# A change to a kernel

A Trainium2 kernel in raw Bass. Each change is traced through the code before it is run; then its result is given, and at the end why.

## The inputs

From the reference program:

~~~python
kernel_name = 'mk_vit_tower_cls_d2_tok_img1024_r4_8c9fb9'
~~~

The reference program's inputs, by name, type and shape:

~~~text
x: float32 [64, 3, 96, 96]
cls_tok: float32 [1, 1, 256]
L0_tok_W: float32 [256, 768]
L0_tok_b: float32 [256]
L0_tok_cls_token: float32 [1, 1, 256]
L0_tok_pos_embedding: float32 [1, 37, 256]
L0_attn_Wq: float32 [256, 256]
L0_attn_Wk: float32 [256, 256]
L0_attn_Wv: float32 [256, 256]
L0_attn_Wo: float32 [256, 256]
L0_ffn_Wr: float32 [256, 8]
L0_ffn_br: float32 [8]
L0_ffn_W1: float32 [8, 256, 1024]
L0_ffn_b1: float32 [8, 1024]
L0_ffn_W2: float32 [8, 1024, 256]
L0_ffn_b2: float32 [8, 256]
L1_attn_Wq: float32 [256, 256]
L1_attn_Wk: float32 [256, 256]
L1_attn_Wv: float32 [256, 256]
L1_attn_Wgamma: float32 [256, 16]
L1_attn_Wf: float32 [256, 16]
L1_attn_Wg1: float32 [256, 16]
L1_attn_Wg2: float32 [16, 256]
L1_attn_Wo: float32 [256, 256]
L1_attn_norm_w: float32 [256]
L1_ffn_W1: float32 [1024, 256]
L1_ffn_b1: float32 [1024]
L1_ffn_W2: float32 [256, 1024]
L1_ffn_b2: float32 [256]
~~~

## The kernel

This version passes the check below. Parts that the changes do not touch are left out, as marked.

~~~python
from contextlib import ExitStack, contextmanager
from itertools import count
import numpy as np
import concourse.bass as bass
from concourse import mybir
F32 = mybir.dt.float32
F32R = mybir.dt.float32r
BF16 = mybir.dt.bfloat16
ALU = mybir.AluOpType
ACT = mybir.ActivationFunctionType
AX = mybir.AxisListType
P = 128
IMAGES = 64
# ... lines 14 to 27 left out
CHUNKS = 8
CB = IMAGES // CHUNKS
CT = CB * SEQ
CP = CB * PATCHES
IP = CB // 2
# ... lines 33 to 60 left out
def layer_norm_turn(nc, bank, RES, STD, MV, XN, XH, XL, ident, name, loads=(), splits=(),
                    prepare=None, pool_first=None, pool_work=None):
# ... lines 63 to 150 left out
        self.nc, self.bank, self.ident = nc, bank, ident
# ... lines 152 to 215 left out
def add_product_and_stats(nc, bank, RES, BN, MV, OH, OL, wh, wl, name, pool_work=None):
# ... lines 217 to 254 left out
        psum = whole.enter_context(nc.psum_tensor("bank", [P, 8, 512], F32))
        bank = [psum[:, i, :] for i in range(8)]
# ... lines 257 to 278 left out
def front_stage(nc, sb, bank, ins, RES, BN, MV, STD, XN, XH, XL, ident, identb, hmask, att):
    def tiles(c):
        return [t for t in range(TILES) if c * CT < (t + 1) * P <= (c + 1) * CT]
    with ExitStack() as ctx:
# ... lines 283 to 296 left out
        with stage(nc, *pieces, *rings, "table_in", "ident_in", "small_in", "att_in", "table_ready", "cls_ready",
# ... lines 298 to 330 left out
            def _(pe):
                def project(c, m):
                    if c >= 1:
                        pe.wait_ge(added, HALVES * (c - 1) + m + 1)
                    for k in range(KP):
                        if m == 0:
                            if c == 0:
                                pe.wait_ge(w_lo, k + 1)
                            pe.wait_ge(x_lo, KP * c + k + 1)
                        ms = slice(m * P, (m + 1) * P)
                        for n, (left, right) in enumerate(split_products(
                                wh[:, k, ms], wl[:, k, ms], XHI[c % 2][:, k, :], XLO[c % 2][:, k, :])):
                            mm = nc.tensor.matmul(bank[m][:, 0:CP], left, right,
                                                  start=(k == 0 and n == 0), stop=(k == KP - 1 and n == 2))
                    mm.then_inc(product, 1)
# ... lines 346 to 364 left out
                for c in range(CHUNKS + 2):
                    if c < CHUNKS:
                        project(c, 0)
                    for t in tiles(c - 1):
                        turn_tokens(c - 1, t)
                    if c < CHUNKS:
                        project(c, 1)
# ... lines 372 to 421 left out
            def _(dve):
# ... lines 423 to 428 left out
                def add_table(c, m):
                    dve.wait_ge(product, HALVES * c + m + 1)
                    tokens = ET[:, m, c * CT:(c + 1) * CT].rearrange("p (b s) -> p b s", b=CB)
                    nc.vector.tensor_tensor(tokens[:, :, 2:SEQ], bank[m][:, 0:CP].rearrange("p (b s) -> p b s", b=CB),
                                            spread(table[:, m, 2:SEQ], 1, CB), ALU.add).then_inc(added, 1)
# ... lines 434 to 500 left out
def attention_buffers(sb, ctx):
    b = dict(wh=sb(ctx, "att_wh", [P, 5, HALVES, D], F32R), wl=sb(ctx, "att_wl", [P, 5, HALVES, D], F32R),
             cos=sb(ctx, "cos", [P, SEQ]), sin=sb(ctx, "sin", [P, SEQ]), causal=sb(ctx, "causal", [P, SEQ], BF16),
             emask=sb(ctx, "in_pair", [P, 2]),
             SH=[sb(ctx, f"chunk_hi{i}", [P, HALVES, CB, PAD], F32R) for i in range(2)],
             SL=[sb(ctx, f"chunk_lo{i}", [P, HALVES, CB, PAD], F32R) for i in range(2)],
             QT=[sb(ctx, f"q_t{i}", [P, HALVES, CB, PAD]) for i in range(2)])
    b["zeroed"] = [t[:].bitcast(F32) for t in b["SH"] + b["SL"]] + [t[:] for t in b["QT"]]
    return b
def softmax_attention(nc, sb, psum, bank, xh_c, xl_c, ident, identb, b):
    with ExitStack() as ctx:
        b["RC"] = sb(ctx, "rope_cos", [P, 2, CB, SEQ])
        b["RS"] = sb(ctx, "rope_sin", [P, 2, CB, SEQ])
        b["KT"] = sb(ctx, "k_t", [P, HALVES, CB, SEQ])
        b["PR"] = sb(ctx, "probs", [P, 2, HEADS, PAD])
        b["VB"] = [sb(ctx, f"v_pairs{i}", [P, CB, PAIRS, 2 * HD]) for i in range(2)]
# ... lines 517 to 520 left out
        b["KX"] = [sb(ctx, f"k_in_pair{i}", [P, HALVES, CB, 2, SEQ]) for i in range(2)]
        attention_pipeline(nc, psum, bank, xh_c, xl_c, ident, identb, b["emask"], b)
def attention_pipeline(nc, psum, bank, xh_c, xl_c, ident, identb, emask, b):
# ... lines 524 to 535 left out
    with stage(nc, "in_hi", "in_lo", "proj", "roped_c", "roped_s", "roped", "k_wide_0", "k_wide_1",
               "v_proj", "v_out", "scores", "maxed", "shifted", "exped", "summed", "inverted",
               "normed", "p_turned", "p_out", "out_t", "out_hi", "out_lo", "zeroed") as (
            block, in_hi, in_lo, proj, roped_c, roped_s, roped, k_wide_0, k_wide_1,
            v_proj, v_out, scores, maxed, shifted, exped, summed, inverted,
            normed, p_turned, p_out, out_t, out_hi, out_lo, zeroed):
        @block.tensor
        def _(pe):
            def project(k, n):
                if n >= 2:
                    pe.wait_ge(roped_c if n % 2 == 0 else roped_s, IP * k + n // 2)
                elif k >= 1:
                    pe.wait_ge(v_out, 4 * (IP * k - 1 + n))
                tensor, m = jobs[n]
                passes = [x for h in range(HALVES) for x in split_products(
                    wh[:, tensor, h, m * P:(m + 1) * P], wl[:, tensor, h, m * P:(m + 1) * P],
                    xh_c[:, h, k, :], xl_c[:, h, k, :])]
                for i, (left, right) in enumerate(passes):
                    mm = nc.tensor.matmul(bank[6 + n % 2][:, 0:CT], left, right,
                                          start=(i == 0), stop=(i == len(passes) - 1))
                mm.then_inc(proj, 1)
            def values(k, p):
# ... lines 558 to 562 left out
                else:
                    pe.wait_ge(v_out, 4 * (IP * k + p - 1))
# ... lines 565 to 604 left out
            def attend(n):
                c, p = n // IP, n % IP
                if p == 0:
                    pe.wait_ge(v_out, 4 * IP * (c + 1))
# ... lines 609 to 617 left out
            def dense(k, d):
                if k >= CHUNKS:
                    return
                if d < JOBS:
                    project(k, d)
# ... lines 623 to 637 left out
        def _(dve):
            def low_in(k):
                if k >= 2:
                    dve.wait_ge(v_proj, IP * (k - 1))
                for m in range(HALVES):
                    nc.vector.tensor_copy(SL[k % 2][:, m, :, 0:SEQ], xl_c[:, m, k, :].bitcast(F32).rearrange(
                        "p (b s) -> p b s", b=CB)).then_inc(in_lo, 1)
            def rope(k, d):
# ... lines 646 to 652 left out
                nc.vector.tensor_tensor(part[:, r % 2], bank[6 + d % 2][:, 0:CT].rearrange("p (b s) -> p b s", b=CB),
                                        spread(angle[:, :], 1, CB), ALU.mult).then_inc(done, 1)
# ... lines 655 to 699 left out
        def _(act):
            def high_in(k):
                if k >= 2:
                    act.wait_ge(v_proj, IP * (k - 1))
                for m in range(HALVES):
                    nc.scalar.activation(SH[k % 2][:, m, :, 0:SEQ], xh_c[:, m, k, :].bitcast(F32).rearrange(
                        "p (b s) -> p b s", b=CB), ACT.Copy).then_inc(in_hi, 1)
# ... lines 707 to 724 left out
            def values_out(k, d):
# ... lines 726 to 731 left out
                for s in range(2):
                    v4 = bank[6 + p % 2][half(s), 0:D].rearrange("p (g e d) -> p g e d", e=2, d=HD)
                    for e in range(2):
                        nc.scalar.activation(VB[k % 2][half(e), 2 * p + s, :, e * HD:(e + 1) * HD],
                                             v4[:, :, e, :], ACT.Copy).then_inc(v_out, 1)
# ... lines 737 to 1134 left out
        after = sb(ctx, "after", [P, P], F32R)
# ... lines 1136 to 1205 left out
def output_tail(nc, bank, ins, RES, BN, MV, STD, XN, XH, XL, ident, identr, G1, wg2s, woh, wol,
# ... lines 1207 to 1213 left out
    with stage(nc, "f_loaded", "eps_set", "ones_set", "abs_sum", "f_sum", "scale", "cut", "is_up", "is_down", "tern",
# ... lines 1215 to 1249 left out
        def _(pe):
# ... lines 1251 to 1282 left out
            def project(t):
                pe.wait_ge(lo_1, t + 1)
                if t < 2:
                    pe.wait_ge(y_ready, LEAD + t)
                else:
                    pe.wait_ge(summed, t - 1)
                passes = [x for k in range(HALVES) for x in split_products(
                    XH[:, k, cols(t)], XL[:, k, cols(t)], woh[:, k, :], wol[:, k, :])]
                for n, (left, right) in enumerate(passes):
                    mm = nc.tensor.matmul(bank[6 + t % 2][:, 0:D], left, right,
                                          start=(n == 0), stop=(n == len(passes) - 1))
                mm.then_inc(product, 1)
# ... lines 1295 to 1367 left out
            for j in range(TILES + 3):
# ... lines 1369 to 1371 left out
                if 0 <= j - 1 < TILES:
                    project(j - 1)
# ... lines 1374 to 1547 left out
                measured(t)
            magnitude(0)
            measured(7)
            measured(8)
            gated_stats(LEAD - 1)
            gated_aggregate(LEAD - 2)
            gated_aggregate(LEAD - 1)
            inverses(0)
            for i in range(2):
                whole_out(i, 0)
                whole_out(i, 1)
            magnitude(1)
            for j in range(TILES + 5):
                if 0 <= j - 1 < TILES:
                    low_gated(j - 1)
                if j == 2:
                    for i in range(2):
                        low_out(i, 0)
                        low_out(i, 1)
                if j == 3:
                    scales()
                if 0 <= j - 3 < TILES:
                    inverse(j - 3)
                gated(j + LEAD)
                if 0 <= j - 4 < TILES:
                    low_sum(j - 4)
                if 0 <= j - 2 < TILES:
                    add(j - 2)
                gated_stats(j + LEAD)
                if 0 <= j - 2 < TILES:
                    sum_stats(j - 2)
                gated_aggregate(j + LEAD)
                if 0 <= j - 2 < TILES:
                    sum_aggregate(j - 2)
                if j in (6, 11):
                    inverses(1 if j == 6 else 2)
        @block.gpsimd
        def _(pool):
            pool.wait_ge(cut, 2)
            for i in range(2):
                for q in range(PARTS):
                    n, qs = i * PARTS + q, slice(q * D, (q + 1) * D)
                    if i:
                        pool.wait_ge(ternary, n - PARTS + 1)
                    nc.gpsimd.tensor_scalar(up[:, qs], flat[i][:, qs], S[:, 2, i:i + 1], None, ALU.is_gt).then_inc(ups, 1)
                    nc.gpsimd.tensor_scalar(down[:, qs], flat[i][:, qs], S[:, 3, i:i + 1], None,
                                            ALU.is_lt).then_inc(downs, 1)
                    pool.wait_ge(ups, n + 1)
                    pool.wait_ge(downs, n + 1)
                    nc.gpsimd.tensor_tensor(tern[i][:, qs], up[:, qs], down[:, qs], ALU.subtract).then_inc(ternary, 1)
VALUE_BANKS = (2, 3, 4, 5)
HALF = SEQ // 2
HB = 32
LANES = IP * HEADS
DECAYS = 4
KINDS = D + 2 * HEADS
T_BATCHES = (range(0, 8), range(8, 16), range(16, HALF))
def solve_buffers(sb, ctx):
    return {
        "PA1": sb(ctx, "qk_and_ak1", [P, IP, HEADS, 2, SEQ], side="right"),
        "VH1": sb(ctx, "values1", [P, IP, HEADS, HD], side="right"),
        "GZ": sb(ctx, "step_scale", [P, 3, IP, HEADS], side="right"),
        "RX": sb(ctx, "u1_then_rest", [P, LANES, HD], side="right"),
        "OW": sb(ctx, "out_whole", [P, 2, 2, HALVES, 2, SEQ], side="right"),
        "TS": sb(ctx, "inverse_t", [P, LANES * HALF + TAIL], side="right"),
    }
def delta_buffers(sb, ctx, XN, late):
    spare = XN[:].rearrange("p t d -> p (t d)")
    products = 2 * (HALF - 1) * (HALF - 1)
    return {
        **late,
        "PA": [sb(ctx, "qk_and_ak0", [P, IP, HEADS, 2, SEQ]), late["PA1"]],
        "VH": [sb(ctx, "values0", [P, IP, HEADS, HD]), late["VH1"], sb(ctx, "values2", [P, IP, HEADS, HD])],
        "QK": [sb(ctx, f"q_and_k{i}", [P, HALVES, CB, 2, SEQ]) for i in range(2)],
        "SH": sb(ctx, "dchunk_hi", [P, HALVES, CB, PAD], F32R),
        "SL": sb(ctx, "dchunk_lo", [P, HALVES, CB, PAD], F32R),
        "KQ": sb(ctx, "k_square_then_norm", [P, HALVES, CT]),
        "SQ": sb(ctx, "sig_qk", [P, 2, CT]),
        "KX": sb(ctx, "dk_in_pair", [P, HALVES, CB, 2, PAD]),
        "SV": sb(ctx, "sig_v", [P, IP, KINDS]),
        "LF": sb(ctx, "log_f_parts", [P, 2, IP, HEADS], F32R),
        "PD": spare[:, 0:products].rearrange("p (h c s) -> p h c s", h=2, c=HALF - 1),
        "LZ": spare[:, products:products + 4 * LANES].rearrange("p (n i g) -> p n i g", n=4, i=IP),
        "MS": sb(ctx, "decay_steps", [P, 2, 2, HPH, SEQ], F32R),
        "DS": sb(ctx, "decay", [P, DECAYS, HPH, SEQ]),
        "AS": sb(ctx, "a_rows", [P, 2, HALF, HALF]),
        "TT": sb(ctx, "inverse", [P, 2, HB, HALF]),
    }
def delta_layer(nc, psum, bank, buffers, stages):
    Q, K, O = range(3)
    (PA, VH, SH, SL, KQ, SQ, KX, SV, GZ, LF, RX, PD, LZ, MS, DS, AS, TT, OW, TS) = (buffers[n] for n in (
        "PA", "VH", "SH", "SL", "KQ", "SQ", "KX", "SV", "GZ", "LF", "RX", "PD", "LZ", "MS", "DS", "AS", "TT", "OW", "TS"))
    (wh, wl, wvfh, wvfl, same, after, here, free_row, emask, ident, XH, XL, xh_c, xl_c) = (buffers[n] for n in (
        "wh", "wl", "wvfh", "wvfl", "same", "after", "here", "free_row", "emask", "ident", "XH", "XL", "xh_c", "xl_c"))
    wgh, wgl, G1, wg2, wg2s = (buffers[n] for n in ("wgh", "wgl", "G1", "wg2", "wg2s"))
    NK = KQ
    spans = [slice(t, min(t + 512, TOKENS)) for t in range(0, TOKENS, 512)]
    jobs = ((K, 0), (K, 1), (Q, 0), (Q, 1))
    def lane_rows(z):
        return PA[z % 2].rearrange("p i g x t -> p (i g) x t")
    def lane_values(y):
# ... lines 1649 to 1658 left out
    def images(t):
        return t.rearrange("p (b s) -> p b s", b=CB)
# ... lines 1661 to 1670 left out
    with stage(nc, "dproj", "sig", "silu", "k_sq", "k_n2", "k_max", "k_log", "k_inv",
               "k_unit", "in_pair", "dv_proj", "dv_sig", "dv_out", "z_parts", "z_act", "lf_whole", "lf_hi", "lf_lo",
               "scale_ready", "steps_ready", "d_log", "d_exp",
               "dscores", "pa_ready", "a_in", "scale_in", "a_taken", "t_mult", "t_solved", "t_out", "t_back",
               "u1_done", "u1_back", "r_done", "r_scaled", "rx_ready", "u2_done", "u2_back", "in_hi",
               "in_lo", "do_done", "do_odd", "do_whole", "do_hi", "do_lo",
               "g1", "g1_out", "g1_again", "g1_lo", "wg2_hi", "wg2_lo", "masks", "zeroed") as (
            block, proj, sig, silu, k_sq, k_n2, k_max, k_log, k_inv,
            k_unit, in_pair, v_proj, v_sig, v_out, z_parts, z_act, lf_whole, lf_hi, lf_lo,
            scale_ready, steps_ready, d_log, d_exp,
            dscores, pa_ready, a_in, scale_in, a_taken, t_mult, t_solved, t_out, t_back,
            u1_done, u1_back, r_done, r_scaled, rx_ready, u2_done, u2_back, in_hi,
            in_lo, o_done, o_odd, o_whole, o_hi, o_lo,
            g1_ready, g1_out, g1_again, g1_lo, wg2_hi, wg2_lo, masks, zeroed):
        @block.tensor
        def _(pe):
            def part(c, nxt, z, y):
                first = nxt == 0
                def project(n):
                    if nxt is None:
                        return
                    if n == 0 and nxt >= 1:
                        pe.wait_ge(k_max, HALVES * nxt)
                    if n == 0 and z:
                        pe.wait_ge(t_back, 3 * z)
                    if n >= 2:
                        pe.wait_ge(silu, 4 * nxt + n - 1)
                    tensor, m = jobs[n]
                    passes = [x for k in range(HALVES) for x in split_products(
                        wh[:, tensor, k, m * P:(m + 1) * P], wl[:, tensor, k, m * P:(m + 1) * P],
                        xh_c[:, k, nxt, :], xl_c[:, k, nxt, :])]
                    for i, (left, right) in enumerate(passes):
                        mm = nc.tensor.matmul(bank[6 + n % 2][:, 0:CT], left, right,
                                              start=(i == 0), stop=(i == len(passes) - 1))
                    mm.then_inc(proj, 1)
                def key_norm(m):
                    if nxt is None:
                        return
                    pe.wait_ge(k_sq, HALVES * nxt + m + 1)
                    pe.wait_ge(silu, 4 * nxt + m + 3)
                    nc.tensor.matmul(bank[6 + m][:, 0:CT], same[:, :], KQ[:, m, :],
                                     start=True, stop=True).then_inc(k_n2, 1)
                def values(p):
                    if c is None:
                        return
                    if p == 0:
                        pe.wait_ge(in_hi, HALVES * (c + 1))
                        pe.wait_ge(in_lo, HALVES * (c + 1))
                        if c == 0:
                            pe.wait_ge(g1_lo, len(spans))
                        else:
                            pe.wait_ge(d_exp, CB * c)
                    passes = [x for k in range(HALVES) for x in split_products(
                        pair(SH, p, k), pair(SL, p, k), wvfh[:, k, :], wvfl[:, k, :])]
                    for i, (left, right) in enumerate(passes):
                        mm = nc.tensor.matmul(bank[VALUE_BANKS[p]][:, 0:KINDS], left, right,
                                              start=(i == 0), stop=(i == len(passes) - 1))
                    mm.then_inc(v_proj, 1)
                def decay(b):
                    if c is None:
                        return
                    pe.wait_ge(steps_ready, CB * c + b + 1)
                    if b >= 2:
                        pe.wait_ge(d_exp, CB * c + b - 1)
                    else:
                        pe.wait_ge(v_out, IP * c + b + 3)
                    for part in range(2):
                        mm = nc.tensor.matmul(bank[4 + b % 2][:, 0:CT], after[:, :],
                                              MS[:, b % 2, part].rearrange("p g t -> p (g t)"),
                                              start=(part == 0), stop=(part == 1))
                    mm.then_inc(d_log, 1)
                def score(p):
                    if c is None:
                        return
                    if p == 0:
                        pe.wait_ge(in_pair, 2 * HALVES * (c + 1))
                        pe.wait_ge(v_out, IP * c + 2)
                        if y is not None:
                            pe.wait_ge(o_whole, 4 * (y + 1))
                        elif z is not None:
                            pe.wait_ge(a_taken, z + 1)
                    else:
                        pe.wait_ge(pa_ready, 2 * CB * c + 4 * p)
                    for m in range(HALVES):
                        for e in range(2):
                            ts = slice((2 * m + e) * 2 * SEQ, (2 * m + e + 1) * 2 * SEQ)
                            for s in range(2):
                                for g in range(PPH):
                                    rows = slice(g * QUAD, (g + 1) * QUAD)
                                    mm = nc.tensor.matmul(psum[half(s), g, ts], KX[rows, m, 2 * p + s, e, :],
                                                          buffers["QK"][c % 2][rows, m, 2 * p + s].rearrange("p x t -> p (x t)"),
                                                          start=True, stop=True)
                    mm.then_inc(dscores, 1)
                def low_part(i):
                    if not first:
                        return
                    passes = [x for k in range(HALVES) for x in split_products(
                        wgh[:, k, :], wgl[:, k, :], XH[:, k, spans[i]], XL[:, k, spans[i]])]
                    for n, (left, right) in enumerate(passes):
                        mm = nc.tensor.matmul(bank[i][0:HD, 0:spans[i].stop - spans[i].start], left, right,
                                              start=(n == 0), stop=(n == len(passes) - 1))
                    mm.then_inc(g1_ready, 1)
                def a_rows():
                    if z is None:
                        return
                    pe.wait_ge(pa_ready, 2 * CB * (z + 1))
                    pe.wait_ge(scale_ready, z + 1)
                    for r in range(4):
                        nc.tensor.matmul(psum[half(r // 2), r % 2, 0:HALF],
                                         GZ[block_rows(r), z % 3].rearrange("p i g -> p (i g)"),
                                         ident[block_rows(r), r * HB:r * HB + HALF], start=True, stop=True)
                    for t in range(1, HALF):
                        for r in range(4):
                            s, h = r // 2, r % 2
                            mm = nc.tensor.matmul(psum[half(s), h, t * HALF:(t + 1) * HALF],
                                                  lane_rows(z)[block_rows(r), :, 1, HALF * h + t],
                                                  ident[block_rows(r), r * HB:r * HB + HALF], start=True, stop=True)
                    mm.then_inc(a_in, 1)
                def inverse_out(k):
                    if z is None:
                        return
                    pe.wait_ge(t_solved, (HALF - 1) * z + T_BATCHES[k][-1])
                    if k == 2:
                        pe.wait_ge(t_back, 3 * z + 1)
                    elif nxt is not None:
                        pe.wait_ge(k_max, HALVES * nxt + k + 1)
                    elif z >= 1:
# ... lines 1798 to 1802 left out
                                                  ident[half(s), half(s)], start=True, stop=True)
                    mm.then_inc(t_out, 1)
                def place(lane):
                    n = lane % (LANES // 2) * HD
                    return slice(n, n + HD)
                def first_half(j):
                    if y is None:
                        return
                    if j == 0:
                        pe.wait_ge(t_back, 3 * (y + 1))
                    if z is not None:
                        pe.wait_ge(a_taken, z + 1)
                    elif y >= 1:
                        pe.wait_ge(o_whole, 4 * y)
                    for lane in range(LANES)[lanes(j)]:
                        for s in range(2):
                            rows = block_rows(2 * s)
                            mm = nc.tensor.matmul(psum[PAD * s:PAD * s + HALF, j, place(lane)],
                                                  TS[rows, lane * HALF:(lane + 1) * HALF], lane_values(y)[rows, lane, :],
                                                  start=True, stop=True)
                    mm.then_inc(u1_done, 1)
                def remainder(j):
                    if y is None:
                        return
                    pe.wait_ge(u1_back, 2 * y + j + 1)
                    for lane in range(LANES)[lanes(j)]:
                        for s in range(2):
                            rows = block_rows(2 * s)
                            mm = nc.tensor.matmul(psum[PAD * s + HB:PAD * s + HB + HALF, j, place(lane)],
                                                  lane_rows(y)[rows, lane, 1, HALF:SEQ], RX[rows, lane, :],
                                                  start=True, stop=True)
                    mm.then_inc(r_done, 1)
                def second_half(j):
                    if y is None:
                        return
                    pe.wait_ge(rx_ready, 2 * y + j + 1)
                    for lane in range(LANES)[lanes(j)]:
                        for s in range(2):
                            rows = block_rows(2 * s + 1)
                            mm = nc.tensor.matmul(psum[PAD * s + HB:PAD * s + HB + HALF, j, place(lane)],
                                                  TS[rows, lane * HALF:(lane + 1) * HALF], RX[rows, lane, :],
                                                  start=True, stop=True)
                    mm.then_inc(u2_done, 1)
                def output(j):
                    if y is None:
                        return
                    pe.wait_ge(u2_back, 2 * y + j + 1)
                    if j == 0 and c is None and y >= 1:
                        pe.wait_ge(o_whole, 4 * y)
                    if j == 0 and c is not None:
                        pe.wait_ge(v_out, IP * c + 2)
                    for p in (2 * j, 2 * j + 1):
                        for m in range(HALVES):
                            for s in range(2):
                                for g in range(PPH):
                                    lane = p * HEADS + m * HPH + 2 * g
                                    mm = nc.tensor.matmul(
# ... lines 1860 to 1872 stand in the diff
                remainder(0)
                project(2)
                low_part(3)
                remainder(1)
                project(3)
                low_part(4)
                second_half(0)
                decay(0)
                second_half(1)
                decay(1)
                output(0)
                output(1)
                key_norm(0)
                key_norm(1)
                decay(2)
                score(0)
                decay(3)
                inverse_out(0)
                score(1)
                decay(4)
                decay(5)
                score(2)
                decay(6)
                decay(7)
                score(3)
                inverse_out(1)
                inverse_out(2)
            for k in range(stages):
                part(*roles(k))
        @block.scalar
        def _(act):
            def part(c, nxt, z, y):
                first = nxt == 0
                def forget_parts(p):
                    if c is None:
                        return
                    if p == 0 and c >= 1:
                        act.wait_ge(lf_whole, c)
                        act.wait_ge(scale_ready, c)
                    act.wait_ge(v_proj, IP * c + p + 1)
                    v = bank[VALUE_BANKS[p]][:, D:D + HEADS]
                    nc.scalar.activation(LZ[:, 0, p], v, ACT.Relu, scale=-1.0).then_inc(z_parts, 1)
                    nc.scalar.activation(LZ[:, 1, p], v, ACT.Abs).then_inc(z_parts, 1)
                def forget_logs():
                    if c is None:
                        return
                    act.wait_ge(z_parts, 2 * IP * (c + 1))
# ... lines 1920 to 1922 left out
                def sigmoid_values(p):
                    if c is None:
                        return
                    nc.scalar.activation(SV[:, p, :], bank[VALUE_BANKS[p]][:, 0:KINDS], ACT.Sigmoid).then_inc(v_sig, 1)
                def sigmoid(n):
                    if nxt is None:
                        return
                    act.wait_ge(proj, 4 * nxt + n + 1)
                    if 4 * nxt + n >= 2:
                        act.wait_ge(silu, 4 * nxt + n - 1)
                    nc.scalar.activation(SQ[:, n % 2], bank[6 + n % 2][:, 0:CT], ACT.Sigmoid).then_inc(sig, 1)
# ... lines 1934 to 1942 left out
                def decay(b):
                    if c is None:
                        return
                    act.wait_ge(d_log, CB * c + b + 1)
                    if CB * c + b >= DECAYS:
                        act.wait_ge(pa_ready, 2 * (CB * c + b - DECAYS + 1))
# ... lines 1949 to 1957 left out
                def inverse_back(k):
                    if z is None:
                        return
                    n = len(T_BATCHES[k])
                    act.wait_ge(t_out, 3 * z + k + 1)
                    nc.scalar.activation(
                        TS[:, 0:LANES * HALF].rearrange("p (l t) -> p t l", t=HALF)[:, T_BATCHES[k][0]:T_BATCHES[k][-1] + 1],
                        bank[6 + k % 2][:, 0:n * LANES].rearrange("p (t l) -> p t l", t=n), ACT.Copy).then_inc(t_back, 1)
                def first_back(j):
                    if y is None:
                        return
                    act.wait_ge(u1_done, 2 * y + j + 1)
                    nc.scalar.activation(RX[:, lanes(j), :], bank[j][:, :].rearrange("p (l d) -> p l d", d=HD),
                                         ACT.Copy).then_inc(u1_back, 1)
                def solution(j):
                    if y is None:
                        return
                    act.wait_ge(u2_done, 2 * y + j + 1)
                    nc.scalar.activation(solved(y)[:, j * LANES // 4:(j + 1) * LANES // 4, :],
                                         bank[j][:, :].rearrange("p (l d) -> p l d", d=2 * HD), ACT.Copy).then_inc(u2_back, 1)
                def padded(m):
                    if nxt is None:
                        return
                    if c is not None:
                        act.wait_ge(v_proj, IP * (c + 1))
                    if first:
                        act.wait_ge(zeroed, 4)
                    nc.scalar.activation(by_half(SH[:, m])[:, :, :, 0:HALF],
                                         by_half(images(xh_c[:, m, nxt, :].bitcast(F32))), ACT.Copy).then_inc(in_hi, 1)
                    nc.scalar.activation(by_half(SL[:, m])[:, :, :, 0:HALF],
                                         by_half(images(xl_c[:, m, nxt, :].bitcast(F32))), ACT.Copy).then_inc(in_lo, 1)
                def odd_out(j, s):
                    if y is None:
                        return
                    act.wait_ge(o_done, 2 * y + j + 1)
                    if j == 0 and s == 0 and y >= 1:
                        act.wait_ge(o_lo, 4 * y)
                    nc.scalar.activation(OW[:, j, s], own_and_other(j, s)[:, :, :, 1], ACT.Copy,
                                         scale=emask[:, 1:2]).then_inc(o_odd, 1)
                def high_out(j, s):
                    if y is None:
                        return
                    act.wait_ge(o_whole, 4 * y + 2 * j + s + 1)
                    nc.scalar.activation(out_view(xh_c, y, j, s), OW[:, j, s], ACT.Copy).then_inc(o_hi, 1)
                nc.scalar.preload_act_table_set("natural_log_exp_and_others")
                for p in range(IP):
# ... lines 2004 to 2017 stand in the diff
                sigmoid(3)
                for i in range(len(spans)):
                    low_high(i)
                nc.scalar.preload_act_table_set("natural_log_exp_and_others")
                solution(0)
                decay(0)
                solution(1)
                decay(1)
                for j in range(2):
                    odd_out(j, 0)
                    odd_out(j, 1)
                for j in range(2):
                    high_out(j, 0)
                    high_out(j, 1)
                inverse_norms()
                decay(2)
                decay(3)
                inverse_back(0)
                for b in range(4, CB):
                    decay(b)
                inverse_back(1)
                inverse_back(2)
            for k in range(stages):
                part(*roles(k))
        @block.vector
        def _(dve):
            def part(c, nxt, z, y):
                first = nxt == 0
                def a_out():
                    if z is None:
                        return
                    dve.wait_ge(a_in, z + 1)
                    if z == 0:
                        dve.wait_ge(zeroed, 8)
                    nc.vector.tensor_copy(AS[:, :, 0, :], psum[:, 0:2, 0:HALF]).then_inc(scale_in, 1)
                    dve.wait_ge(scale_in, z + 1)
                    nc.vector.tensor_tensor(AS[:, :, 1:HALF, :],
                                            psum[:, 0:2, HALF:HALF * HALF].rearrange("p h (t s) -> p h t s", s=HALF),
                                            spread(AS[:, :, 0, 1:HALF], 3, HALF), ALU.mult).then_inc(a_taken, 1)
                def inverse_row(t):
                    if z is None:
                        return
                    if t == 1:
                        dve.wait_ge(a_taken, z + 1)
                    else:
                        dve.wait_ge(t_solved, (HALF - 1) * z + t - 1)
# ... lines 2064 to 2067 left out
                def log_forget():
                    if c is None:
                        return
                    dve.wait_ge(z_act, 2 * (c + 1))
                    nc.vector.scalar_tensor_tensor(out=LZ[:, 3], in0=LZ[:, 0], scalar=-1.0, in1=LZ[:, 1],
                                                   op0=ALU.mult, op1=ALU.subtract).then_inc(lf_whole, 1)
                    dve.wait_ge(lf_whole, c + 1)
                    nc.vector.tensor_copy(LF[:, 0], LZ[:, 3]).then_inc(lf_hi, 1)
                    dve.wait_ge(lf_hi, c + 1)
                    nc.vector.tensor_tensor(LF[:, 1], LZ[:, 3], LF[:, 0].bitcast(F32), ALU.subtract).then_inc(lf_lo, 1)
# ... lines 2078 to 2092 left out
                def values_of(p):
                    if c is None:
                        return
                    dve.wait_ge(v_sig, IP * c + p + 1)
                    nc.vector.tensor_tensor(VH[c % 3][:, p].rearrange("p g d -> p (g d)"),
                                            bank[VALUE_BANKS[p]][:, 0:D], SV[:, p, 0:D], ALU.mult).then_inc(v_out, 1)
# ... lines 2099 to 2109 left out
                def weigh(b):
# ... lines 2111 to 2113 left out
                    dve.wait_ge(d_exp, CB * c + b + 1)
# ... lines 2115 to 2117 left out
                    for e in range(2):
                        n = 2 * m + e
                        nc.vector.tensor_tensor(
# ... lines 2121 to 2123 left out
                            ALU.mult).then_inc(pa_ready, 1)
# ... lines 2125 to 2128 left out
                    scale = GZ[:, y % 3].rearrange("p i g -> p (i g)")
                    nc.vector.tensor_tensor(RX[:, lanes(j), :], bank[j][:, :].rearrange("p (l d) -> p l d", d=HD),
                                            spread(scale[:, lanes(j)], 2, HD), ALU.mult).then_inc(r_scaled, 1)
                    dve.wait_ge(r_scaled, 2 * y + j + 1)
                    nc.vector.tensor_tensor(RX[:, lanes(j), :], RX[:, lanes(j), :], lane_values(y)[:, lanes(j), :],
                                            ALU.add).then_inc(rx_ready, 1)
                def whole_out(j, s):
                    if y is None:
                        return
                    dve.wait_ge(o_odd, 4 * y + 2 * j + s + 1)
                    nc.vector.scalar_tensor_tensor(
                        out=OW[:, j, s], in0=own_and_other(j, s)[:, :, :, 0], scalar=emask[:, 0:1], in1=OW[:, j, s],
                        op0=ALU.mult, op1=ALU.add).then_inc(o_whole, 1)
                def low_out(j, s):
                    if y is None:
                        return
                    dve.wait_ge(o_hi, 4 * y + 2 * j + s + 1)
                    nc.vector.tensor_tensor(out_view(xl_c, y, j, s), OW[:, j, s], out_view(xh_c, y, j, s).bitcast(F32),
                                            ALU.subtract).then_inc(o_lo, 1)
                def gate_parts():
                    if not first:
                        return
                    dve.wait_ge(wg2_hi, 1)
                    nc.vector.tensor_tensor(wg2s[GATE_PARTS[1], :], wg2[:, :],
                                            wg2s[GATE_PARTS[0], :].bitcast(F32), ALU.subtract).then_inc(wg2_lo, 1)
                    for i, ts in enumerate(spans):
                        dve.wait_ge(g1_out, i + 1)
                        nc.vector.tensor_tensor(G1[GATE_PARTS[2], ts], bank[i][0:HD, 0:ts.stop - ts.start],
                                                G1[GATE_PARTS[0], ts].bitcast(F32), ALU.subtract).then_inc(g1_lo, 1)
                def decay_masks():
                    if not first:
                        return
                    nc.vector.tensor_scalar(free_row[:, 2:3], free_row[:, 0:1], -1.0, None, ALU.mult).then_inc(masks, 1)
                    nc.vector.tensor_scalar(free_row[:, 3:4], free_row[:, 0:1], PAST, 1.0, ALU.mult,
                                            ALU.add).then_inc(masks, 1)
                    dve.wait_ge(zeroed, 1)
                    for s in range(2):
                        nc.vector.tensor_scalar(
                            after[half(s), half(s)].rearrange("p (h s) -> p h s", h=2)[:, :, 0:HALF],
                            here[half(s), :].rearrange("p (h s) -> p h s", h=2), -1.0, 1.0,
                            ALU.mult, ALU.add).then_inc(masks, 1)
                    dve.wait_ge(masks, 1)
                    for s in range(2):
                        nc.vector.tensor_scalar(
                            after[half(s), half(1 - s)].rearrange("p (h s) -> p h s", h=2)[:, :, 0:HALF],
                            here[half(s), :].rearrange("p (h s) -> p h s", h=2), 1.0, free_row[half(s), 2:3],
                            ALU.subtract, ALU.mult).then_inc(masks, 1)
# ... lines 2176 to 2193 stand in the diff
                with_values(1)
                silu_of(3)
                gate_parts()
                step_scale()
                for t in range(13, 17):
                    inverse_row(t)
                for j in range(2):
                    whole_out(j, 0)
                    whole_out(j, 1)
                bounded(0)
                bounded(1)
                for j in range(2):
                    low_out(j, 0)
                    low_out(j, 1)
                weigh(0)
                weigh(1)
                inverse_row(17)
                weigh(2)
                weigh(3)
                inverse_row(18)
                weigh(4)
                weigh(5)
                unit_key(0)
                unit_key(1)
                weigh(6)
                weigh(7)
            for k in range(stages):
                part(*roles(k))
        @block.gpsimd
        def _(pool):
            def part(c, nxt, z, y):
                first = nxt == 0
                def keys_in_pair(m, e):
                    if c is None:
                        return
                    if m == 0 and e == 0:
                        pool.wait_ge(k_unit, HALVES * (c + 1))
                        if c >= 1:
                            pool.wait_ge(dscores, IP * c)
                    nc.gpsimd.tensor_tensor(
                        by_half(KX[:, m, :, e, :])[:, :, :, 0:HALF], by_half(buffers["QK"][c % 2][:, m, :, 1, :]),
                        spread(spread(spread(emask[:, e], 1, CB), 2, 2), 3, HALF), ALU.mult).then_inc(in_pair, 1)
                def steps(b):
                    if c is None:
                        return
                    if b == 0:
                        pool.wait_ge(lf_lo, c + 1)
                    if b == 0 and c == 0:
                        pool.wait_ge(masks, 7)
                    if CB * c + b >= 2:
                        pool.wait_ge(d_log, CB * c + b - 1)
# ... lines 2245 to 2281 left out
                for b in range(2, CB):
# ... lines 2283 to 2442 left out
~~~

## The check

Each version is built for the chip and then run in the instruction-level simulator with its race detector on. The run must end, and the outputs must be finite and agree with the reference within bounds. A version can fail by a data race, a semaphore race, a deadlock, NaN or inf, wrong values, a read of memory that it has not written, or a refusal by the build. The simulator fills memory that was never written with NaN and refuses most reads of bytes that still belong to an earlier tile.

## Change 1, to the kernel above

~~~diff
--- before.py
+++ after.py
@@ -1860,13 +1860,13 @@
                                         own_and_other(j, s)[32 * g:32 * g + 32, m, p % 2], solved(y)[half(s), lane // 2, :],
                                         lane_rows(y)[half(s), lane:lane + 2, 0, :], start=True, stop=True)
                     mm.then_inc(o_done, 1)
-                a_rows()
                 for p in range(IP):
                     values(p)
+                a_rows()
                 low_part(0)
                 low_part(1)
+                project(0)
                 first_half(0)
-                project(0)
                 first_half(1)
                 project(1)
                 low_part(2)
@@ -2004,14 +2004,12 @@
                     forget_parts(p)
                 forget_logs()
                 nc.scalar.preload_act_table_set("sigmoid_and_others")
-                sigmoid_values(0)
-                sigmoid_values(1)
+                for p in range(IP):
+                    sigmoid_values(p)
+                sigmoid(0)
                 first_back(0)
-                sigmoid(0)
-                sigmoid_values(2)
                 first_back(1)
                 sigmoid(1)
-                sigmoid_values(3)
                 padded(0)
                 sigmoid(2)
                 padded(1)
@@ -2176,18 +2174,18 @@
                     dve.wait_ge(masks, 6)
                     nc.vector.tensor_scalar(here[:, :], here[:, :], free_row[:, 3:4], None, ALU.mult).then_inc(masks, 1)
                 decay_masks()
+                log_forget()
+                values_of(0)
                 a_out()
-                for t in range(1, 9):
+                values_of(1)
+                for t in range(1, 5):
                     inverse_row(t)
-                log_forget()
+                values_of(2)
+                values_of(3)
                 silu_of(0)
-                values_of(0)
-                values_of(1)
-                for t in range(9, 12):
+                for t in range(5, 12):
                     inverse_row(t)
                 silu_of(1)
-                values_of(2)
-                values_of(3)
                 with_values(0)
                 silu_of(2)
                 inverse_row(12)
~~~

### Trace

1. Hunks in order.
   - PE `part`: `a_rows()` (banks 0 and 1, waits `pa_ready`, `scale_ready`) moves behind `values(0..3)` (banks 2 to 5, `v_proj`). `project(0)` (bank 6) moves before `first_half(0)` (bank 0).
   - ACT: all four `sigmoid_values` (SV, `v_sig`) come first, and `sigmoid(0)` (SQ, bank 6) precedes `first_back(0)` (RX, bank 0).
   - DVE: `log_forget` and `values_of(0)` go before `a_out`. `values_of(1)` follows it, then rows 1 to 4, `values_of(2)` and `values_of(3)`, `silu_of(0)`, and rows 5 to 11.

2. Sizes. The inverse rows run to 18, so HALF = 19 and SEQ = 38. CB = 8 and IP = 4. `output` slices `32 * g:32 * g + 32` for `g in range(PPH)` over 128 rows, which gives PPH = 4. `score` writes `psum[half(s), g, ts]`, so it fills banks 0 to 3. This agrees with its wait at p = 0, `v_out >= IP * c + 2`, which frees value banks 2 and 3. `decay` uses banks 4 and 5 and waits for `v_out` of values 2 and 3.

3. Does the moved DVE work deadlock? `log_forget` waits `z_act`, which follows `z_parts`, then `v_proj`. PE now issues `values` before `a_rows`. `values` waits `in_hi` and `in_lo` (`padded`, the stage before), `d_exp >= CB * c` (the stage before) and, at c = 0, `g1_lo` (`gate_parts`, the stage before). `values_of(0)` needs `v_sig`, which ACT gives after the logs. After that `a_out` needs `a_in`, which needs only earlier stages' `pa_ready` and `scale_ready`. No cycle shows.

4. Does `project(0)` before `first_half(0)` deadlock? `project(0)` waits `k_max` and `t_back >= 3 * z`, both from earlier stages. `first_half` waits `a_taken`, set by `a_out`, which stands before `silu_of(0)`. `sigmoid(0)` waits for `proj`, already issued, and older `silu`. Closed.

5. Is LF overwritten while GPSIMD `steps` of the last chunk reads it? PE `decay(7)` waited `steps_ready >= CB * c + b + 1` for that chunk before the new `v_proj`, and `log_forget` descends from `v_proj`. Closed for these printed users.

6. Are banks 2 to 5 free when `values` writes them? Take the stage with c = 1, z = 0. Before the change, PE first ran `a_rows`: `pe.wait_ge(pa_ready, 2 * CB * (z + 1))`, that is 16. It is reached only when `weigh(0)` to `weigh(7)` of chunk 0 have ended. Now `values(0)` comes first, with `in_hi >= 4`, `in_lo >= 4` and `d_exp >= 8`.

7. Banks 4 and 5: the `decay` logs were read by ACT, and `d_exp >= 8` covers all eight. Closed. Banks 2 and 3: the last writer is `score(3)` of chunk 0, and its readers are the DVE `weigh` instructions, which raise `pa_ready`. Their input operand line is left out, but `score` itself waits `pa_ready >= 2 * CB * c + 4 * p` before overwriting the same banks, which shows that this count marks their release.

8. Does another wait cover `weigh(6)` and `weigh(7)`?
   - `score(3)` waits `pa_ready >= 12`: `weigh` 0 to 5 only.
   - ACT `decay(7)` waits `pa_ready >= 2 * (7 - DECAYS + 1)` = 8: `weigh` 0 to 3. So `d_exp >= 8` says nothing about 6 and 7; those wait for `d_exp` and run after it.
   - DVE ends a stage with `weigh(5)`, `unit_key(0)`, `unit_key(1)`, `weigh(6)`, `weigh(7)`; nothing earlier on that queue signals their end.
   - `inverse_out(1)` and `(2)` return at once in the stage with c = 0, since z is None. In later stages they wait `t_solved`, `t_back` and `k_max`; `t_solved` is complete at `inverse_row(18)`, before `weigh(4)`. The printed lines tie neither `t_back` nor `k_max` to `weigh(7)`.
   - `in_hi` and `in_lo` come from `padded`, earlier in ACT's stage and independent of those weighs.

9. The interval is real. `weigh(6)` depends on `score(3)`, whose results are issued just before the stage ends on PE. At c = 1, `values(0)` follows immediately and needs nothing newer. It writes all 128 partitions of bank 2 with KINDS = D + 2 * HEADS columns, and `values(1)` does so in bank 3, while DVE still reads chunk 0's scores there. The Trainium skill's PSUM page says TensorE writing and VectorE reading one bank and quadrant at once is a collision error, and that the hardware does not arbitrate; order must come from a semaphore.

10. Remaining places. `a_rows` still holds its own `pa_ready` wait for banks 0 and 1. `values_of` writes `VH[c % 3]`, while y = c - 2 reads another slot, if the roles step by one. `low_part` runs only in the first stage. The four early sigmoids read banks after their `v_proj`, and `score(0)` and `decay` keep their `v_out` waits. None adds a fault.

11. The fault in steps 6 to 9 stands: moving `a_rows` behind `values` takes from `values` the only printed wait for `weigh(6)` and `weigh(7)`. No hang precedes it. The forecast is an unordered write against read on PSUM banks 2 and 3 at the stage with c = 1, reported as a race before any values are compared.

Verdict before the run: it fails with a data race (chance of passing: 5 in 100).

### Result

The version failed with a data race.

~~~text
PsumBankConflict: PSUM bank conflict (core 0): DVE READ(bank) and the earlier PE WRITE(bank) both use PSUM bank 2, partitions 0-31, and nothing orders them: the earlier instruction is PE instruction #8444 and engine DVE is only synchronized with PE instructions through #8443.
Prior Instruction I-15181 :  PE Matmult wait:S[d_exp]>=8 out=[dt.float32@bank_set+1024:[[4096, 128], [1, 288]]] in=[dt.float32r@delta_wvfh_75_set:[[576, 128], [1, 288]], dt.float32r@dchunk_hi_102_set:[[1024, 128], [1, 128]]] start_tensor_calc=True stop_tensor_calc=False tile_size=(128, 128) tile_position=(0, 0) 
Current Instruction I-21844 : DVE TensorTensor wait:S[dscores]>=4 out=[dt.float32@qk_and_ak0_97_set+3648:[[4864, 128], [152, 4], [1, 76]]] in=[dt.float32@bank_set:[[4096, 128], [512, 4], [1, 76]], dt.float32@decay_110_set+608:[[1216, 128], [76, 4], [0, 2], [1, 38]]] op=AluOpType.mult  update:S[pa_ready]++1
~~~

## Trying a fix

Steps 6 to 9 found it. PE #8444 (`d_exp` >= 8, 288 columns at `bank_set+1024`) is `values(0)` at c = 1. The DVE read, `dscores` >= 4, output offset 3648 = 3 * 1216, is `weigh(6)`. `values` needs its own `pa_ready >= 2 * CB * c`.

~~~diff
--- before.py
+++ after.py
@@ -1721,4 +1721,5 @@
                         else:
                             pe.wait_ge(d_exp, CB * c)
+                            pe.wait_ge(pa_ready, 2 * CB * c)
                     passes = [x for k in range(HALVES) for x in split_products(
                         pair(SH, p, k), pair(SL, p, k), wvfh[:, k, :], wvfl[:, k, :])]
~~~

At c = 1 the wait is 16, reached only after both halves of `weigh(7)`, so banks 2 and 3 are free for `values`. The next `pa_ready` increments need `score(0)`, later on PE, so the count cannot run ahead. `a_rows` made the same wait at this stage start before the change, so a new deadlock is unlikely. The moved order of `values`, `a_rows` and `project(0)` stays. The remaining risk is a dependency in the left-out lines. Chance of passing: 91 in 100.

The patched version passed the check.

The run confirms that the added `pa_ready` wait orders the last weighs before the value matmuls under this check; the patched version was not run on a chip. It cures the fault and keeps the moved order. It forbids running `values(0)` beside the end of `weigh`, which was the fault. Behind it on the same queue it holds `values(2)` and `values(3)` too, whose banks 4 and 5 `d_exp` had already freed, as far as the printed lines show. No further place to mend shows in the printed lines.

## Why change 1 failed

A matmul may write a PSUM bank and quadrant that another engine reads only when semaphore waits, its own or earlier ones on its queue, order it behind the last reader there. The rule comes from the message and the Trainium skill's PSUM page: TensorE and VectorE accesses to one bank and quadrant need a semaphore. Before the change, `a_rows()` stood first on PE, and `values` inherited its wait for all eight weighs. A chip is exposed too: overlap raises a collision error with wrong data.

The trace in hindsight. The forecast was right. Steps 6 to 9 decided it: 16 is needed for all eight weighs, while `score(3)` proves only 12 and ACT's `decay(7)` only 8. Step 8 is loose where it says that `weigh(6)` and `weigh(7)` run after `d_exp >= 8`: `weigh(6)` waits only for 7. Neither is shown done by that count. Steps 7 and 8 rested partly on left-out lines, the score operand of `weigh` and the setters of `k_max`. The message prints that operand, whose pattern spans four banks, and settles that nothing ordered the reported pair. Bank 3 against `values(1)` follows from the code, though the message names only bank 2. Steps 3, 5 and 10 also lean on left-out code. The trace named no second fault, and the patched version passed.

To carry over. When an instruction group moves ahead of another on one queue, list the semaphore waits that it used to inherit, and check by count that its own waits, with those still ahead of it on the queue, order it behind the last users of each buffer it overwrites, here PSUM banks across the stage boundary.
